# A change to a kernel

A Trainium2 kernel in raw Bass. Each change is traced through the code before it is run; then its result is given, and at the end why.

## The inputs

From the reference program:

~~~python
kernel_name = 'mk_lm_tower_d2_tok_ids256_r4_93718d'
~~~

The reference program's inputs, by name, type and shape:

~~~text
x: int32 [32, 512]
L0_tok_freq_bands: float32 [32]
L0_tok_w1: float32 [64, 128]
L0_tok_b1: float32 [128]
L0_tok_gamma: float32 [128]
L0_tok_beta: float32 [128]
L0_tok_w2: float32 [128, 64]
L0_tok_b2: float32 [64]
L0_attn_w_qkv: float32 [64, 192]
L0_attn_b_qkv: float32 [192]
L0_attn_w_proj: float32 [64, 64]
L0_attn_b_proj: float32 [64]
L0_ffn_router_w: float32 [8, 64]
L0_ffn_w1: float32 [8, 64, 64]
L0_ffn_b1: float32 [8, 64]
L0_ffn_w2: float32 [8, 64, 64]
L0_ffn_b2: float32 [8, 64]
L1_attn_Wqkv: float32 [64, 192]
L1_attn_bqkv: float32 [192]
L1_ffn_Wr: float32 [64, 8]
L1_ffn_br: float32 [8]
L1_ffn_W1: float32 [8, 64, 64]
L1_ffn_b1: float32 [8, 64]
L1_ffn_g1: float32 [8, 64]
L1_ffn_be1: float32 [8, 64]
L1_ffn_m1: float32 [8, 64]
L1_ffn_v1: float32 [8, 64]
L1_ffn_W2: float32 [8, 64, 64]
L1_ffn_b2: float32 [8, 64]
L1_ffn_g2: float32 [8, 64]
L1_ffn_be2: float32 [8, 64]
L1_ffn_m2: float32 [8, 64]
L1_ffn_v2: float32 [8, 64]
L1_ffn_Wo: float32 [8, 64, 64]
L1_ffn_bo: float32 [8, 64]
~~~

## The kernel

This version passes the check below. Parts that the changes do not touch are left out, as marked.

~~~python
from contextlib import ExitStack
import math
import numpy as np
import concourse.bass as bass
from concourse import mybir
F32 = mybir.dt.float32
F32R = mybir.dt.float32r
BF16 = mybir.dt.bfloat16
I32 = mybir.dt.int32
ALU = mybir.AluOpType
ACT = mybir.ActivationFunctionType
AX = mybir.AxisListType.X
NB, T, D = 32, 512, 64
NP = NB // 2
NQ = NB // 4
LAST = NP // 4 - 1
HID = 2 * D
NF = D // 2
NE = 8
EP = NE // 2
NH, DH = 8, 8
HL = NH // 2
ROUTES = 32
W_OUT, W_TURNED = 18, 17
KW, DIL = 31, 2
TG = T // DIL
QT = 32
NT = TG // QT
WIN = 64
LN_EPS = 1e-5
BN_EPS = 1e-3
NEG = -1.0e30
MIRROR_NORM = math.sqrt(2.0 / ((D ** -0.5 - 1.0) ** 2 + (D - 1.0) / D))
MIRROR_FIRST, MIRROR = (D ** -0.5 - 1.0) * MIRROR_NORM, D ** -0.5 * MIRROR_NORM
# ... lines 35 to 41 stand in the diff
_at = 0
for _name, _n in CONST_PARTS:
    CONST_AT[_name] = (_at, _n)
    _at += _n
CONST_COLS = _at
SECOND_CONST, THIRD_CONST = CONST_AT["cos"][0], CONST_AT["house"][0]
def constants():
    c = {}
    c["ident"] = np.eye(128)
    w = np.full(D, MIRROR)
    w[0] = MIRROR_FIRST
    c["house"] = np.kron(np.eye(2), np.eye(D) - np.outer(w, w))
# ... lines 54 to 63 stand in the diff
    c["mean128"] = np.full((128, 128), 1.0 / HID)
    t = np.arange(T)[:, None] * np.arange(NF)[None, :] % T * (2 * np.pi / T)
    dft = np.concatenate([np.cos(t), -np.sin(t)], 1)
    c["dft"] = dft.reshape(4, 128, 2 * NF).transpose(1, 0, 2).reshape(128, -1)
    step = np.float32(2.0 * np.pi / T)
    shift = (step * np.arange(T, dtype=np.float32)[None, :]) * np.arange(NF, dtype=np.float32)[:, None]
    shift = shift.astype(np.float64)
    c["cos"], c["sin"] = np.tile(np.cos(shift), (4, 1)), np.tile(np.sin(shift), (4, 1))
    c["group"] = np.kron(np.eye(4), np.ones((NF, 1)))
    c["own"] = np.tile(np.eye(NB), (4, 1))
# ... lines 74 to 98 left out
    return np.ascontiguousarray(np.concatenate([c[n] for n, _ in CONST_PARTS], 1).astype(np.float32))
class Buffers:
    pass
def allocate(nc, ctx):
    s = Buffers()
    def sb(name, shape, dt=F32):
        return ctx.enter_context(nc.sbuf_tensor(name, shape, dt))
    s.const = sb("const", [128, CONST_COLS])
# ... lines 107 to 118 left out
    s.a0_wqk = s.w_in[:, 0:256].rearrange("p (c n) -> p c n", c=2)
# ... lines 120 to 132 left out
    at = 0
# ... lines 134 to 142 left out
    s.rstd = sb("n_rstd", [128, NP // 4, T])
    s.n_sq, s.n_var, s.n_ln, s.n_rstd, s.n_z, s.n_zero, *s.n_hop = [ctx.enter_context(nc.semaphore("n_s_" + x)) for x in (
# ... lines 145 to 147 left out
    s.n_bc = [ctx.enter_context(nc.semaphore(f"n_s_bc{k}")) for k in range(4)]
# ... lines 149 to 162 left out
def const(s, name, rows=128):
    at, n = CONST_AT[name]
    return s.const[0:rows, at:at + n]
def col(s, name, k=0):
    return s.cols[:, COLS[name] + k:COLS[name] + k + 1]
def cols_of(s, name):
    return s.cols[:, COLS[name]:COLS[name] + WIDTH[name]]
# ... lines 170 to 175 stand in the diff
    for e2 in range(2):
        n = 64 * e2
        hf = slice(n, n + 64)
        for name, src in [("a0_bq", a["L0_attn_b_qkv"][0:D]), ("a0_bk", a["L0_attn_b_qkv"][D:2 * D]),
                          ("a0_bv", a["L0_attn_b_qkv"][2 * D:3 * D]), ("a0_bp", a["L0_attn_b_proj"]), ("a1_bq", a["L1_attn_bqkv"][0:D]),
# ... lines 181 to 209 left out
def prepare(nc, s, a):
    with ExitStack() as ctx:
        def sb(name, shape, dt=F32):
            return ctx.enter_context(nc.sbuf_tensor(name, shape, dt))
        def sem(name):
            return ctx.enter_context(nc.semaphore(name))
# ... lines 216 to 228 left out
        bias = sb("bias", [HID, NB])
# ... lines 230 to 232 left out
        ps = [ctx.enter_context(nc.psum_tensor(f"prep_ps{n}", [128, 512], F32)) for n in range(8)]
        p_signal, p_spec, p_phase, p_mag, p_w1, p_gram, p_bias_t, p_bias = ps
        zeroed, x_loaded, const_loaded, w1_loaded = sem("zeroed"), sem("x_loaded"), sem("const_loaded"), sem("w1_loaded")
        other_loaded = sem("other_loaded")
        dve, act, pe = sem("prep_dve"), sem("prep_act"), sem("prep_pe")
        block = ctx.enter_context(nc.Block())
# ... lines 239 to 243 left out
        others = [(col(s, "gamma"), column(a["L0_tok_gamma"])), (col(s, "beta"), column(a["L0_tok_beta"])), (s.tok_w2[:], a["L0_tok_w2"])]
# ... lines 245 to 272 left out
        def _(te):
            ident, ident32 = const(s, "ident"), const(s, "ident", NB)[:, 0:NB]
# ... lines 275 to 279 left out
            dft = const(s, "dft").rearrange("p (c n) -> p c n", c=4)
# ... lines 281 to 297 left out
        def _(ve):
# ... lines 299 to 304 left out
            group = const(s, "group").unsqueeze(1)
# ... lines 306 to 341 left out
            step(v.tensor_tensor(s.gram[:], p_gram[:, 0:128], const(s, "block"), ALU.mult))
# ... lines 343 to 381 left out
def nth(stage, pair):
    return NP * stage + pair + 1
def quad(stage, n):
    return NP // 4 * stage + n + 1
def square(nc, s, p):
    return nc.gpsimd.tensor_tensor(s.sq[p % 8][:], row(s.h, p), row(s.h, p), ALU.mult)
def variance(nc, s, n, bank, start=True, stop=True):
    at = CONST_AT["others"][0] + 6 - 2 * n
    for j in range(4):
        mm = nc.tensor.matmul(bank[32 * j:32 * j + 32, :], s.const[:, at:at + 32], s.sq[4 * (n % 2) + j][:], start=start, stop=stop, skip_group_check=True)
    return mm
def hop(sp, s, stage, tile):
    sp.dma_start(s.spread[stage, tile], s.rstd[:, tile, :]).then_inc(s.n_hop[tile], 16)
def hop_done(stage, tile):
    return 16 * (stage + 1 if tile == 0 else stage)
def spread(sp, s, stage, p, tile):
    for b in range(2):
# ... lines 399 to 405 stand in the diff
def done(n):
    return n + (1 + CREDITS)
def give_credits(eng, *semaphores):
    for sem in semaphores:
        eng.sem_inc(sem, CREDITS)
def row(t, n):
    return t[:, bass.ds(n, 1), :].rearrange("p a b -> p (a b)")
# ... lines 413 to 422 left out
        for lead, stage in stages:
# ... lines 424 to 432 left out
        for lead, stage in stages:
            if k + lead < last * unroll:
                stage(Step(turns, k + lead, unroll))
def unrolled(count, unroll, *stages):
    most = max(lead for lead, _ in stages)
    for n in range(-most, count):
        for lead, stage in stages:
            if 0 <= n + lead < count:
                stage(Step((n + lead) // unroll, (n + lead) % unroll, unroll))
# ... lines 442 to 444 left out
def turn_rows(nc, w, reflect, tmp, total, signal, waited, parts=range(4)):
# ... lines 446 to 453 left out
    if 2 in parts:
        v.wait_ge(signal, waited + 2)
        v.tensor_tensor(tmp, total.unsqueeze(2).broadcast_to([128, n, D]), wide, ALU.mult).then_inc(signal, 1)
# ... lines 457 to 459 left out
def token_features(nc, s, a, windows):
    with ExitStack() as ctx:
        def sb(name, shape, n=2, dt=F32):
            return [ctx.enter_context(nc.sbuf_tensor(f"tf_{name}{k}", shape, dt)) for k in range(n)]
        def ps(name, shape, n):
            return [ctx.enter_context(nc.psum_tensor(f"tf_{name}{k}", shape, F32)) for k in range(n)]
        def sem(name):
            return ctx.enter_context(nc.semaphore("tf_" + name))
        loads = later_loads(s, a)
        feat = [s.z[:, NP + q, :] for q in range(NQ)]
# ... lines 470 to 472 left out
        rstd = s.z[:, 14, :]
        tmp = s.z[:, NP + NQ:NP + NQ + 3, :].rearrange("p a (n d) -> p (a n) d", d=D)[:, 0:W_TURNED, :]
        split, own = sb("split", [64, T], 1, F32R)[0], sb("own", [64, NB, NF], 1, F32R)[0]
        squared, offset = sb("squared", [128, HID], 1)[0], sb("offset", [128, 1], 1)[0]
        total = sb("total", [128, W_TURNED + 2], 1)[0]
# ... lines 478 to 483 stand in the diff
        ROWS = NQ - 1
        uses = [("spread", 0), ("spread", 1)]
        for q in range(NQ):
            uses += [("out", p) for p in (2 * q - 2, 2 * q - 1) if p >= 0] + [("spread", n) for n in (q + 2,) if n < NQ]
        uses += [("out", NP - 2), ("out", NP - 1)]
        use = {what: n for n, what in enumerate(uses)}
        def bank(what):
            return p_m[use[what] % 3]
# ... lines 492 to 494 left out
        def _(sp):
            for dst, src in loads[EARLY_LOADS:]:
                sp.dma_start(dst, src, allow_slow_non_contiguous=True).then_inc(s.loaded, 16)
            sp.wait_ge(s.n_rstd, quad(0, LAST))
            hop(sp, s, 0, 0)
        @block.gpsimd
        def _(pool):
            nc.gpsimd.tensor_copy(own[:], const(s, "own", 64).unsqueeze(2).broadcast_to([64, NB, NF])).then_inc(s_own, 1)
            nc.gpsimd.tensor_tensor(bias_rows, s.bias_t[:].unsqueeze(1).broadcast_to([128, NQ, HID]),
                                    const(s, "batch").unsqueeze(2).broadcast_to([128, NQ, HID]), ALU.mult).then_inc(s_rows, 1)
# ... lines 505 to 512 left out
            for kind in range(4):
                nc.gpsimd.tensor_copy(s.winmask[:, :, kind, :], wm[:, kind, :].unsqueeze(1).broadcast_to([128, HL, WIN])).then_inc(s.n_zero, 1)
            nc.gpsimd.tensor_copy(s.ident_b[:], const(s, "ident")).then_inc(s.n_zero, 1)
            nc.gpsimd.tensor_copy(s.pick[:].rearrange("p s a b -> p (s a b)"), const(s, "pick")).then_inc(s.n_zero, 1)
            pool.wait_ge(s.n_zero, 10)
            for p in range(NP):
                pool.wait_ge(s_moved, use["out", p] + 1)
                if p >= 8:
                    pool.wait_ge(s.n_var, quad(0, p // 4 - 2))
# ... lines 522 to 526 left out
        def _(te):
            house = const(s, "house")
            nc.tensor.matmul(p_m[2][:, 0:1], house, col(s, "tok_b2"), start=True, stop=True, skip_group_check=True).then_inc(s_x, 1)
            at = CONST_AT["place"][0] + 28
            def variance_of(q):
                te.wait_ge(s_prod, q + 1)
                for j in range(4):
                    mm = nc.tensor.matmul(p_var[32 * j:32 * j + 32, :], s.const[:, at - 4 * q:at - 4 * q + 32], prod[q % 2], start=(q == 0), stop=(q == NQ - 1),
                                          skip_group_check=True)
                mm.then_inc(s_var, 1)
            for q in range(NQ):
# ... lines 538 to 540 left out
                nc.tensor.matmul(q_bank(q), s.gram[:], feat[q], start=True, stop=True, skip_group_check=True).then_inc(s_q, 1)
# ... lines 542 to 547 left out
            def spread_of(q):
                claim(("spread", q))
                nc.tensor.matmul(bank(("spread", q))[:], own[:, 4 * q:4 * q + 4, :].rearrange("p j f -> p (j f)"), split[:],
                                 start=True, stop=True, skip_group_check=True).then_inc(s_m, 1)
# ... lines 552 to 569 left out
            def token_variance(n):
                te.wait_ge(s.n_sq, nth(0, 4 * n + 3))
                variance(nc, s, n, p_var, n == 0, n == LAST).then_inc(s.n_var, 1)
# ... lines 573 to 590 left out
            nc.tensor.matmul(p_z[0][:, 0, :], house, s.w_in[:], start=True, stop=True, skip_group_check=True).then_inc(s_x, 1)
            out_of(NP - 1)
            nc.tensor.matmul(p_z[1][:, 1, 128:129], house, col(s, "a0_bp"), start=True, stop=False, skip_group_check=True)
            nc.tensor.matmul(p_z[1][:, 1, 128:129], s.a0_wp.rearrange("p b d -> p (b d)"), col(s, "a0_bv"), start=False, stop=True, skip_group_check=True)
            nc.tensor.matmul(p_z[1][:, 1, 0:128], house, s.a1_wvk.rearrange("p m d -> p (m d)"), start=True, stop=True, skip_group_check=True).then_inc(s_x, 1)
# ... lines 596 to 601 stand in the diff
            for q in range(NQ):
                if q >= 2:
                    sc.wait_ge(s_feat, q - 1)
                nc.scalar.activation(part[q % 2], const(s, "cos"), ACT.Identity, scale=s.phase[:, 0, q:q + 1]).then_inc(s_part, 1)
            sc.wait_ge(s_var, NQ)
            sc.wait_ge(s_offset, 3)
            nc.scalar.activation(rstd, p_var[:], ACT.Ln, bias=offset[:]).then_inc(s_ln, 1)
            sc.wait_ge(s_ln, 1)
            nc.scalar.activation(rstd, rstd, ACT.Exp, scale=-0.5).then_inc(s_rstd, 1)
            sc.wait_ge(s_rstd, 1)
            sc.preload_act_table_set("gelu_and_others")
            for p in range(NP):
# ... lines 614 to 616 left out
                nc.scalar.activation(g[p % 4], p_z[p % 2][:], ACT.Gelu, scale=col(s, "gamma"), bias=col(s, "beta")).then_inc(s_g, 1)
            sc.preload_act_table_set("natural_log_exp_and_others")
            sc.wait_ge(s.n_var, quad(0, LAST))
            nc.scalar.activation(s.rstd[:, 0, :], p_var[:], ACT.Ln, bias=s.eps[:]).then_inc(s.n_ln, 1)
            sc.wait_ge(s.n_ln, 1)
            nc.scalar.activation(s.rstd[:, 0, :], s.rstd[:, 0, :], ACT.Exp, scale=-0.5).then_inc(s.n_rstd, 4)
        @block.vector
        def _(ve):
# ... lines 625 to 627 left out
                v.scalar_tensor_tensor(out=feat[q], in0=const(s, "sin"), scalar=s.phase[:, 1, q:q + 1], in1=part[q % 2],
                                       op0=ALU.mult, op1=ALU.add).then_inc(s_feat, 1)
            def products(q):
                ve.wait_ge(s_q, q + 1)
# ... lines 632 to 648 left out
            v.tensor_copy(col(s, "tok_b2"), p_m[2][:, 0:1]).then_inc(s_fetched, 1)
            turn_rows(nc, s.tok_w2[:].unsqueeze(1), const(s, "reflect"), tmp[:, 0:1, :], total[:, W_TURNED:W_TURNED + 1], s_turned, 0)
            ve.wait_ge(s_rstd, 1)
            v.tensor_copy(split[:], rstd[0:64, :]).then_inc(s_split, 1)
            ve.wait_ge(s_split, 1)
            v.tensor_tensor(split[32:64, :], rstd[32:64, :], split[32:64, :].bitcast(F32), ALU.subtract).then_inc(s_split, 1)
            def scale(q):
                what = ("spread", q)
                ve.wait_ge(s_m, use[what] + 1)
                v.tensor_tensor(feat[q], bank(what)[:], feat[q], ALU.mult).then_inc(s_moved, 1)
            def tokens(p):
                what = ("out", p)
                ve.wait_ge(s_m, use[what] + 1)
                v.tensor_scalar(row(s.h, p), bank(what)[:], col(s, "tok_b2"), None, ALU.add).then_inc(s_moved, 1)
# ... lines 663 to 683 left out
            kept = const(s, "kept")
            ve.wait_ge(s_x, 2)
            v.tensor_scalar(s.w_in[:], p_z[0][:, 0, :], kept, None, ALU.mult).then_inc(s_fetched, 1)
            ve.wait_ge(s_x, 3)
            v.tensor_copy(col(s, "a0_bp"), p_z[1][:, 1, 128:129]).then_inc(s_fetched, 1)
            v.tensor_scalar(s.a1_wvk.rearrange("p m d -> p (m d)"), p_z[1][:, 1, 0:128], kept, None, ALU.mult).then_inc(s_fetched, 1)
            turn_rows(nc, s.a1_bvk[:, 0:1, :], const(s, "reflect"), tmp[:, 0:1, :], total[:, W_TURNED + 1:W_TURNED + 2], s_turned, 2 * TURNED)
            ve.wait_ge(s_x, 4)
# ... lines 692 to 697 stand in the diff
    with ExitStack() as ctx:
        def sb(name, shape, dt=F32, n=2):
            return [ctx.enter_context(nc.sbuf_tensor(f"na_{name}{k}", shape, dt)) for k in range(n)]
        def ps(name, shape, n=1):
            return [ctx.enter_context(nc.psum_tensor(f"na_{name}{k}", shape, F32)) for k in range(n)]
        def sem(name):
            return ctx.enter_context(nc.semaphore("na_" + name))
        TURNS = 2 * NP
        GROUPS = 2 * 2 * HL
        kblk = [s.z[:, NP + HL * k:NP + HL * k + HL, :].rearrange("p h (two t) -> p h two t", two=2) for k in range(2)]
        q, kk = sb("q", [128, 2, TG]), sb("k", [128, 2, TG])
        e = [s.z[:, NP + 12 + 2 * k:NP + 14 + 2 * k, :].rearrange("p a (g w) -> p (a g) w", w=WIN) for k in range(2)]
        et, rowmax = sb("et", [128, GROUPS // 2, 128]), sb("rowmax", [128, GROUPS])
        rden = sb("rden", [128, GROUPS, 2], n=1)[0]
        on = [s.z[:, NP + 8 + k, :].rearrange("p (a b c d) -> p a b c d", a=2, b=2, c=2) for k in range(2)]
        ot = [s.z[:, NP + 10 + k, :].rearrange("p (two t) -> p two t", two=2) for k in range(2)]
        p_s = ps("ps", [128, 2, HL, 2, WIN], 2)
# ... lines 715 to 720 stand in the diff
            give_credits(pool, s_blk)
            def keys_by_head(at):
# ... lines 723 to 737 stand in the diff
                if p >= 8:
                    pool.wait_ge(s.n_var, quad(1, p // 4 - 2))
                square(nc, s, p).then_inc(s.n_sq, 1)
                if p >= 4:
                    pool.wait_ge(s.n_bc[p % 4], spread_done(1, p - 4))
                    scaled(nc.gpsimd, s, p - 4).then_inc(s.n_z, 1)
            n = [0]
            def step(ins):
                ins.then_inc(s_derived, 1)
                n[0] += 1
                pool.wait_ge(s_derived, n[0])
            def derive(at):
                if at.n == 2:
                    pool.wait_ge(s.bn_ready, 4)
                    derive_norm_scale(nc, s, step)
                if at.n in (3, 4):
                    derive_norm(nc, s, step, str(at.n - 2), (slice(0, NE), slice(NE, NE + EP))[at.n - 3])
                if at.n == 5:
# ... lines 756 to 766 stand in the diff
            for n in range(NP // 4):
                sp.wait_ge(s.n_rstd, quad(1, n))
                hop(sp, s, 1, n)
                if n < NP // 4 - 1:
                    sp.wait_ge(s.n_hop[n], hop_done(1, n))
                    for p in range(4 * n, 4 * n + 4):
                        sp.wait_ge(s.n_z, nth(1, p - 4))
                        spread(sp, s, 1, p, n)
        @block.tensor
        def _(te):
            give_credits(te, s_q, s_k, s_v, s_score, s_et, s_o, s_ot, s_out)
            def keys(at):
                if at.k == 0:
                    j = at.of(2)
                    te.wait_ge(s.n_z, nth(0, j))
# ... lines 782 to 795 stand in the diff
                    window_values(at)
# ... lines 797 to 803 stand in the diff
                        te.wait_ge(s.n_rstd, quad(1, (j - 6) // 4))
                else:
                    te.wait_ge(s_qd, done(min(j + 1, NP - 1)))
                    te.wait_ge(s_h, done(j - 2))
                for t in range(NT // 2):
                    for half in range(2):
                        first = par + DIL * window_start(t + NT // 2 * half)
                        window = row(s.z, j)[:, first:first + DIL * (WIN - 1) + 1:DIL]
                        mm = nc.tensor.matmul(p_m[WIN * half:WIN * half + WIN, 128 * t:128 * t + 128], window, s.a0_wv,
                                              start=True, stop=True, skip_group_check=True)
                mm.then_inc(s_v, 1)
            def turn(at):
                if at.k == 1:
                    j = at.of(2)
                    te.wait_ge(s_on, done(at.n))
                    te.wait_ge(s_vd, done(min(2 * j + 3, TURNS - 1)))
# ... lines 820 to 825 left out
            def project(at):
                if at.k == 1:
                    j = at.of(2)
                    te.wait_ge(s_otd, done(j))
                    te.wait_ge(s_kd, done(min(j + 3, NP - 1)))
                    te.wait_ge(s_vd, done(min(2 * j + 4, TURNS - 1)))
                    nc.tensor.matmul(p_m[:], s.a0_wp.rearrange("p b d -> p (b d)"), ot[j % 2].rearrange("p a b -> p (a b)"), start=True, stop=True).then_inc(s_out, 1)
            def scores(at):
                j, par = at.of(2), at.k
                te.wait_ge(s_diff, done(2 * at.n - 1))
# ... lines 836 to 841 stand in the diff
                    kind = (0, 1, 1, 2)[c]
                    nc.tensor.matmul(p_s[b][QT * c:QT * c + QT, f], s.ident_b[r, r], s.winmask[r, :, kind:kind + 2, :],
                                     start=True, stop=False, skip_group_check=True)
                for half, c, b, f in tiles:
                    r = slice(32 * (2 * b + f), 32 * (2 * b + f) + 32)
                    t = 4 * half + c
                    w = window_start(t)
                    mm = nc.tensor.matmul(p_s[b][QT * c:QT * c + QT, f, :, half, :], q[j % 2][r, par, t * QT:t * QT + QT],
                                          kblk[j % 2][r, :, par, w:w + WIN], start=False, stop=True, skip_group_check=True)
                mm.then_inc(s_score, 1)
            def transposes(b):
                def stage(at):
# ... lines 854 to 856 left out
                        mm = nc.tensor.transpose(p_t[:, c, :], e[b][:, 2 * c:2 * c + 2, :].rearrange("p h w -> p (h w)"), const(s, "ident"))
                    mm.then_inc(s_et, 1)
                return stage
            def values(b):
                def stage(at):
                    j, par = at.of(2), at.k
# ... lines 863 to 866 left out
                    for head in range(NH):
                        at_col = (b * NH + head) * 18
                        for t in range(4):
                            mm = nc.tensor.matmul(p_o[QT * t:QT * t + QT, at_col:at_col + 18], et[b][:, head, QT * t:QT * t + QT],
                                                  v[j % 2][:, par * 4 + t, b, head, :], start=True, stop=True, skip_group_check=True)
                    mm.then_inc(s_o, 1)
                return stage
            def spreads(at):
                if at.n % 8 == 7:
                    n = at.n // 8
# ... lines 877 to 883 stand in the diff
        def _(sc):
            sc.preload_act_table_set("natural_log_exp_and_others")
            give_credits(sc, s_qd, s_kd, s_vd, s_e, s_etd, s_otd)
            sc.wait_ge(s.bn_ready, 2)
            nc.scalar.activation(s.bn_scale, s.bn_var, ACT.Ln).then_inc(s.bn_ready, 1)
            sc.wait_ge(s.bn_ready, 3)
            nc.scalar.activation(s.bn_scale, s.bn_scale, ACT.Exp, scale=-0.5).then_inc(s.bn_ready, 1)
            def fetch_queries(at):
                if at.k == 1:
# ... lines 893 to 907 stand in the diff
                    fetch_values(at)
            def fetch_values(at):
                j, par = at.of(2), at.k
                sc.wait_ge(s_v, done(at.n))
                sc.wait_ge(s_o, done(2 * (at.n - 4) + 1))
                for c in range(2):
                    hf = slice(WIN * c, WIN * c + WIN)
                    out = v[j % 2][hf, par * 4:par * 4 + 4, :, :, DH * c:DH * c + DH]
                    ins = nc.scalar.activation(out.rearrange("p t b h d -> p (t b h) d"), p_m[hf, :].rearrange("p (x d) -> p x d", d=DH), ACT.Copy)
                ins.then_inc(s_vd, 1)
            def exponential(b):
                def stage(at):
                    sc.wait_ge(s_diff, done(2 * at.n + b))
                    nc.scalar.activation(e[b], e[b], ACT.Exp, scale=float(DH) ** -0.5).then_inc(s_e, 1)
                return stage
            def fetch(b):
                def stage(at):
                    sc.wait_ge(s_et, done(2 * at.n + b))
                    sc.wait_ge(s_o, done(2 * (at.n - 1) + b))
                    nc.scalar.activation(et[b][:], p_t[:], ACT.Copy).then_inc(s_etd, 1)
                return stage
            def fetch_output(at):
                if at.k == 1:
# ... lines 931 to 933 left out
                    nc.scalar.activation(ot[j % 2].rearrange("p a b -> p (a b)"), p_m[:], ACT.Copy).then_inc(s_otd, 1)
            def deviations(at):
                if at.n % 8 == 7:
                    n = at.n // 8
                    sc.wait_ge(s.n_var, quad(1, n))
                    sc.wait_ge(s.n_z, nth(0, NP - 1))
# ... lines 940 to 950 stand in the diff
                    scored = p_s[b][:].rearrange("p f h a w -> p (f h a) w")
                    nc.vector.tensor_reduce(rowmax[b][:], scored, AX, ALU.max).then_inc(s_max, 1)
                    ve.wait_ge(s_max, done(2 * at.n + b))
                    ve.wait_ge(s_et, done(2 * (at.n - 1) + b))
                    nc.vector.tensor_tensor(e[b], scored, rowmax[b][:].unsqueeze(2).broadcast_to([128, GROUPS, WIN]), ALU.subtract).then_inc(s_diff, 1)
                return stage
            def normalise(at):
                j, par = at.of(2), at.k
# ... lines 959 to 963 left out
                nc.vector.tensor_tensor(on[j % 2][:, par].rearrange("p a b (h d) -> p (b h) a d", d=DH),
                                        o[:, :, 0:16].rearrange("p g (c d) -> p g c d", c=2),
                                        rden[:].unsqueeze(3).broadcast_to([128, GROUPS, 2, DH]), ALU.mult).then_inc(s_on, 1)
# ... lines 967 to 974 left out
def fetch_swapped(sp, s, p):
    half = [slice(0, 64), slice(64, 128)]
    for x in range(2):
        sp.dma_start(s.swapped[p % 2][half[x], :], row(s.z, p)[half[1 - x], :]).then_inc(s.n_swapped[p % 2], 16)
def mixture_of_experts(nc, s):
    with ExitStack() as ctx:
        def sb(name, shape, dt=F32, n=2):
            return [ctx.enter_context(nc.sbuf_tensor(f"me_{name}{k}", shape, dt)) for k in range(n)]
        def ps(name, shape, n=1):
            return [ctx.enter_context(nc.psum_tensor(f"me_{name}{k}", shape, F32)) for k in range(n)]
# ... lines 985 to 1000 left out
        s_zero, s_hz, s_t, s_ct, s_parts, s_w1, s_c, s_g, s_gw, s_w2, s_even, s_odd = [
            ctx.enter_context(nc.semaphore("me_" + x)) for x in ("zero", "hz", "t", "ct", "s_parts", "w1", "c", "g", "gw", "w2", "s_even", "s_odd")]
        block = ctx.enter_context(nc.Block())
# ... lines 1004 to 1015 left out
        def _(pool):
            nc.gpsimd.memset(ct_in[:], 0.0).then_inc(s_zero, 1)
            give_credits(pool, s_hz)
            def rescale(stage, p):
                pool.wait_ge(s.n_bc[p % 4], spread_done(stage, p))
                scaled(nc.gpsimd, s, p).then_inc(s.n_z, 1)
            def after(at):
# ... lines 1023 to 1031 left out
                nc.gpsimd.tensor_tensor(row(s.h, p), row(s.h, p), even[at.k][:], ALU.add).then_inc(s_hz, 1)
                pool.wait_ge(s_odd, done(p))
                pool.wait_ge(s_hz, done(2 * p))
                nc.gpsimd.tensor_tensor(row(s.h, p), row(s.h, p), odd[at.k][:], ALU.add).then_inc(s_hz, 1)
# ... lines 1036 to 1040 left out
                    nc.gpsimd.tensor_scalar(even[1][:], row(s.z, NP - 1), const(s, "kept"), None, ALU.mult).then_inc(s_hz, 1)
# ... lines 1042 to 1078 left out
                        mm = nc.tensor.transpose(p_r[:, tile * 128:tile * 128 + 128], logits_t[:, tile * 128:tile * 128 + 128], const(s, "ident"))
# ... lines 1080 to 1091 left out
                        mm = nc.tensor.transpose(p_r[:, t * 128:t * 128 + 128], ct_in[:, t, part, :, :, :].rearrange("p b j n -> p (b j n)"), const(s, "ident"))
# ... lines 1093 to 1137 left out
        def _(sc):
# ... lines 1139 to 1162 left out
            def fetch(at):
                if at.k % 8 == 0:
                    sc.wait_ge(s_t, done(at.of(8)))
                    sc.wait_ge(s_w2, done(at.n - 13))
                    nc.scalar.activation(ct_parts[at.of(8) % 2][:], p_r[:], ACT.Copy).then_inc(s_parts, 1)
# ... lines 1168 to 1184 left out
        def _(ve):
# ... lines 1186 to 1191 left out
            def router(at):
# ... lines 1193 to 1259 left out
                if at.k == 15:
                    link(21)
                    v.tensor_copy(parts[:, :, :, :, NE:2 * NE], by_place(middle))
                    for b in range(2):
                        ins = v.tensor_tensor(parts[:, :, b, :, 2 * NE:3 * NE], by_place(weights)[:, :, b], by_place(middle)[:, :, b], ALU.subtract)
# ... lines 1265 to 1285 left out
                    nc.vector.scalar_tensor_tensor(out=even[slot][:], in0=row(s.z, i), scalar=const(s, "kept"), in1=p_y[:, 0, :],
                                                   op0=ALU.mult, op1=ALU.add).then_inc(s_even, 1)
            unrolled(EP * NP, 16, (3, weigh), (2, residual), (AHEAD, router))
CHUNK = 128
CHUNKS = T // CHUNK
def decayed_attention(nc, s):
    with ExitStack() as ctx:
        def sb(name, shape, n=2):
            return [ctx.enter_context(nc.sbuf_tensor(f"da_{name}{k}", shape, F32)) for k in range(n)]
        def ps(name, shape):
            return ctx.enter_context(nc.psum_tensor("da_" + name, shape, F32))
        swapped = s.swapped
        q, kk, qd = sb("q", [128, T]), sb("k", [128, T]), sb("qd", [128, T - CHUNK])
# ... lines 1299 to 1302 left out
        s_zero, s_qk, s_qkd, s_v, s_vd, s_qd, s_s, s_sm, s_w, s_st, s_state, s_y, s_h = [
            ctx.enter_context(nc.semaphore("da_" + x)) for x in ("zero", "qk", "qkd", "v", "vd", "s_qd", "s", "s_sm", "w", "st", "state", "y", "h")]
        block = ctx.enter_context(nc.Block())
# ... lines 1306 to 1309 left out
        def _(sp):
            def fetch(at):
                if at.n >= 2:
                    sp.wait_ge(s_qk, done(at.n - 2))
                    sp.wait_ge(s.n_z, nth(2, at.n))
                    fetch_swapped(sp, s, at.n)
# ... lines 1316 to 1334 left out
            def after(at):
# ... lines 1336 to 1340 left out
        def _(pool):
# ... lines 1342 to 1350 left out
            def after(at):
# ... lines 1352 to 1370 left out
        def _(te):
# ... lines 1372 to 1388 left out
            def scores(at):
# ... lines 1390 to 1422 left out
            def after(at):
# ... lines 1424 to 1432 left out
        def _(sc):
# ... lines 1434 to 1443 left out
            def fetch(at):
                k = at.k
                sc.wait_ge(s_qk, done(at.n))
                sc.wait_ge(s_s, done(at.n - 2))
                sc.wait_ge(s_qd, done(at.n - 2))
                nc.scalar.activation(q[k][:], p_qk[:, 0, :], ACT.Identity, bias=col(s, "a1_bq"))
                nc.scalar.activation(kk[k][:], p_qk[:, 1, :], ACT.Identity, bias=col(s, "a1_bk")).then_inc(s_qkd, 1)
# ... lines 1451 to 1456 left out
            def after(at):
# ... lines 1458 to 1462 left out
        def _(ve):
            give_credits(ve, s_vd, s_sm, s_st, s_h)
            ve.sem_inc(s_state, 2 * CREDITS)
            def values(at):
# ... lines 1467 to 1470 left out
                bias = [s.a1_bvk[:, m, :].unsqueeze(1).broadcast_to([128, 2 * CHUNKS, D]) for m in range(2)]
# ... lines 1472 to 1480 left out
            def states(at):
                ve.wait_ge(s_w, done(at.n))
                ve.wait_ge(s_y, done(at.n - 1))
                for b in range(2):
                    ins = nc.vector.tensor_copy(state[half[b], 0, half[b]], p_w[half[b], 0:D])
                ins.then_inc(s_state, 1)
                for j in range(1, CHUNKS - 1):
                    ve.wait_ge(s_state, 2 * at.n + (2 * CREDITS + j))
                    for b in range(2):
                        ins = nc.vector.scalar_tensor_tensor(out=state[half[b], j, half[b]], in0=state[half[b], j - 1, half[b]], scalar=float(np.float32(ALPHA)) ** CHUNK,
# ... lines 1491 to 1497 left out
def soft_router(nc, s):
    with ExitStack() as ctx:
        def sb(name, shape):
            return ctx.enter_context(nc.sbuf_tensor("sr_" + name, shape, F32))
        def ps(name):
            return ctx.enter_context(nc.psum_tensor("sr_" + name, [128, T], F32))
        def sem(name):
            return ctx.enter_context(nc.semaphore("sr_" + name))
# ... lines 1506 to 1509 left out
        s_scale, s_shift, s_near, s_z, s_sums, s_summed, s_logits, s_link, s_exp, s_zero, s_copies, s_turned, s_by_expert, s_wide, s_weights, s_shifted = [
            sem(x) for x in ("scale", "shift", "near", "z", "sums", "summed", "logits", "link", "exp", "zero", "copies", "turned", "by_expert", "wide", "weights", "shifted")]
        block = ctx.enter_context(nc.Block())
        ENDS = range(4 * LAST, NP)
        def group(j):
# ... lines 1515 to 1525 left out
                mm = nc.tensor.matmul(p_wide[j][:], const(s, "near")[group(j), :], s.rstd[group(j), LAST, :], start=True, stop=True, skip_group_check=True)
# ... lines 1527 to 1531 left out
            nc.tensor.matmul(p_scale[:], const(s, "mean128"), s.bn_diag[:].rearrange("p e n -> p (e n)"), start=True, stop=True).then_inc(s_scale, 1)
# ... lines 1533 to 1547 left out
                mm = nc.tensor.transpose(p_sums[:, c * 128:c * 128 + 128], copies[:, c, :, :].rearrange("p j n -> p (j n)"), const(s, "ident"))
# ... lines 1549 to 1601 left out
def soft_experts(nc, s, out):
    with ExitStack() as ctx:
        def sb(name, shape, n=2):
            return [ctx.enter_context(nc.sbuf_tensor(f"se_{name}{k}", shape, F32)) for k in range(n)]
        def ps(name, shape, n=1):
            return [ctx.enter_context(nc.psum_tensor(f"se_{name}{k}", shape, F32)) for k in range(n)]
        swapped, FETCHED = s.swapped, 16 * NP
        a1, a2 = sb("a1", [128, 2, T]), sb("a2", [128, 2, T])
        odd, res, rows = sb("odd", [128, T]), sb("res", [128, T]), sb("rows", [128, 2, 4, D])
        total, along, first_of = [sb(x, [128, 4, 2]) for x in ("total", "along", "first")]
        p_1, p_2, p_y, p_t = ps("p1", [128, T], 3), ps("p2", [128, 2, T])[0], ps("py", [128, 2, T])[0], ps("pt", [128, T])[0]
        s_w1, s_a1, s_w2, s_a2, s_wo, s_shifted, s_even, s_odd, s_res, s_t, s_rows = [
            ctx.enter_context(nc.semaphore("se_" + x)) for x in (
                "w1", "s_a1", "w2", "s_a2", "wo", "shifted", "s_even", "s_odd", "s_res", "t", "s_rows")]
        s_total, s_along, s_first = [ctx.enter_context(nc.semaphore("se_" + x)) for x in ("s_total", "s_along", "s_first")]
        s_out = [ctx.enter_context(nc.semaphore(f"se_out{k}")) for k in range(2)]
        block = ctx.enter_context(nc.Block())
# ... lines 1619 to 1668 left out
                        mm = nc.tensor.transpose(p_t[:, c * 128:c * 128 + 128], res[slot][:, c::4], const(s, "ident"))
# ... lines 1670 to 1737 left out
        def _(sp):
            for x in s_out:
                sp.sem_inc(x, 16)
            def fetch(at):
                if at.n >= 2:
                    sp.wait_ge(s_w1, done(EP * at.n - (EP + 1)))
                    fetch_swapped(sp, s, at.n)
# ... lines 1745 to 1781 left out
~~~

## The check

Each version is built for the chip and then run in the instruction-level simulator with its race detector on. The run must end, and the outputs must be finite and agree with the reference within bounds. A version can fail by a data race, a semaphore race, a deadlock, NaN or inf, wrong values, a read of memory that it has not written, or a refusal by the build. The simulator fills memory that was never written with NaN and refuses most reads of bytes that still belong to an earlier tile.

## Change 1, to the kernel above

~~~diff
--- before.py
+++ after.py
@@ -35,7 +35,7 @@
 ALPHA = 0.99
 def window_start(t):
     return min(max(t * QT - KW // 2, 0), TG - WIN)
-CONST_PARTS = [("ident", 128), ("dft", 4 * 2 * NF), ("group", 4), ("block", 128), ("cos", T), ("sin", T), ("own", 32), ("place", 60), ("batch", NQ), ("house", 128), ("reflect", D), ("others", 38), ("kept", 1), ("near", 128), ("half_of", 38), ("mean128", 128),
+CONST_PARTS = [("ident", 128), ("dft", 4 * 2 * NF), ("group", 4), ("block", 128), ("cos", T), ("sin", T), ("own", 32), ("place", 60), ("batch", NQ), ("house", 128), ("reflect", D), ("others", 38), ("kept", 1), ("near", 128), ("near_first", 128), ("half_of", 38), ("mean128", 128),
                ("decay", 128), ("chunk_q", 128), ("chunk_k", 1), ("winmask", 4 * WIN), ("headmask", HL), ("vmask", 18), ("rank", NE), ("route_mean", NE),
                ("pick", 2 * EP * 128)]
 CONST_AT = {}
@@ -54,10 +54,10 @@
     c["reflect"] = np.broadcast_to(w, (128, D))
     c["others"] = np.zeros((128, 38))
     c["kept"] = (np.arange(128)[:, None] % D > 0) * 1.0
-    near = np.zeros((4, 32, 2, D))
+    near, near_first = np.zeros((4, 32, 2, D)), np.zeros((4, 32, 2, D))
     for b in range(2):
-        near[:, 2 * LAST + b, b, :] = 1.0
-    c["near"] = near.reshape(128, 128)
+        near[:, 2 * LAST + b, b, :] = near_first[:, b, b, :] = 1.0
+    c["near"], c["near_first"] = near.reshape(128, 128), near_first.reshape(128, 128)
     c["half_of"] = np.zeros((128, 38))
     c["half_of"][0:D, 6] = c["half_of"][D:, 7] = 1.0
     c["others"][1:D, 6] = c["others"][D + 1:, 7] = 1.0 / D
@@ -170,6 +170,7 @@
 def column(ap):
     return ap.rearrange("(p a) -> p a", a=1)
 EARLY_LOADS = 14
+NEAR = 2
 def later_loads(s, a):
     experts = lambda t, e: t.rearrange("p (e d) -> p e d", e=e)
     loads = []
@@ -399,7 +400,10 @@
         r = 32 * (p % 4) + 2 * (p // 4) + b
         sp.dma_start(s.bc[p % 4][64 * b:64 * b + 64, :], s.spread[stage, tile, r].partition_broadcast(D)).then_inc(s.n_bc[p % 4], 16)
 def spread_done(stage, p):
-    return 32 * (NP // 4 * stage + p // 4 + 1)
+    return 32 * (NP // 4 * stage + p // 4 + (p % 4 >= NEAR))
+def near_of(nc, s, p, bank):
+    rows = slice(32 * p, 32 * p + 32)
+    return nc.tensor.matmul(bank[:], const(s, "near_first")[rows, :], s.rstd[rows, 0, :], start=True, stop=True, skip_group_check=True)
 def scaled(eng, s, p):
     return eng.tensor_tensor(row(s.z, p), row(s.h, p), s.bc[p % 4][:], ALU.mult)
 CREDITS = 16
@@ -478,6 +482,7 @@
         p_z, p_m, p_var = ps("pz", [128, 2, T], 2), ps("pm", [128, T], 3), ps("pvar", [128, T], 1)[0]
         s_part, s_feat, s_q, s_prod, s_var, s_offset, s_ln, s_rstd, s_split, s_own, s_rows, s_x, s_turned, s_fetched = [sem(x) for x in (
             "s_part", "s_feat", "q", "s_prod", "var", "s_offset", "ln", "s_rstd", "s_split", "s_own", "s_rows", "x", "turned", "fetched")]
+        s_near = sem("s_near")
         s_m, s_moved, s_z, s_g = [sem(x) for x in ("m", "moved", "z", "s_g")]
         block = ctx.enter_context(nc.Block())
         TURNED = 4
@@ -596,6 +601,8 @@
             nc.tensor.matmul(p_z[0][:, 1, :], house, s.moe_w1[:].rearrange("p e d -> p (e d)"), start=True, stop=True, skip_group_check=True).then_inc(s_x, 1)
             token_variance(LAST)
             nc.tensor.matmul(p_z[1][:, 0, :], house, s.f1_w1[:].rearrange("p e d -> p (e d)"), start=True, stop=True, skip_group_check=True).then_inc(s_x, 1)
+            te.wait_ge(s.n_rstd, quad(0, LAST))
+            near_of(nc, s, 0, p_m[0]).then_inc(s_near, 1)
         @block.scalar
         def _(sc):
             sc.preload_act_table_set("natural_log_exp_and_others")
@@ -692,6 +699,8 @@
             v.tensor_scalar(s.moe_w1[:].rearrange("p e d -> p (e d)"), p_z[0][:, 1, :], kept, None, ALU.mult).then_inc(s_fetched, 1)
             ve.wait_ge(s_x, 5)
             v.tensor_scalar(s.f1_w1[:].rearrange("p e d -> p (e d)"), p_z[1][:, 0, :], kept, None, ALU.mult).then_inc(s_fetched, 1)
+            ve.wait_ge(s_near, 1)
+            v.tensor_tensor(row(s.z, 0), p_m[0][:], row(s.h, 0), ALU.mult).then_inc(s.n_z, 1)
 def window_buffers(nc, ctx):
     return [ctx.enter_context(nc.sbuf_tensor(f"na_v{k}", [128, NT, 2, NH, 18], F32)) for k in range(2)]
 def neighbourhood_attention(nc, s, v):
@@ -715,6 +724,8 @@
         p_t, p_o, p_m = ps("pt", [128, GROUPS // 2, 128])[0], ps("po", [128, 512])[0], ps("pm", [128, 512])[0]
         s_q, s_qd, s_k, s_kd, s_blk, s_v, s_vd, s_score, s_max, s_diff, s_e, s_et, s_etd, s_o, s_rden, s_on, s_ot, s_otd, s_out, s_h, s_derived = [
             sem(x) for x in ("q", "qd", "k", "kd", "blk", "v", "vd", "score", "max", "diff", "e", "et", "etd", "o", "rden", "on", "ot", "otd", "out", "h", "derived")]
+        s_first, s_near = sem("s_first"), sem("near")
+        p_first = p_t[:, 0:4, :].rearrange("p g c -> p (g c)")
         block = ctx.enter_context(nc.Block())
         @block.gpsimd
         def _(pool):
@@ -723,15 +734,18 @@
                 j = at.n
                 pool.wait_ge(s_kd, done(j))
                 pool.wait_ge(s_score, done(2 * j - 3))
-                for h in range(HL):
+                for h in range(HL if j > 0 else HL // 2):
                     ins = nc.gpsimd.tensor_tensor(kblk[j % 2][:, h, :, :], kk[j % 2][:],
                                                   const(s, "headmask")[:, h:h + 1].unsqueeze(2).broadcast_to([128, 2, TG]), ALU.mult)
                 ins.then_inc(s_blk, 1)
             def before(at):
                 if at.n < NP // 2:
                     for p in (2 * at.n, 2 * at.n + 1):
-                        pool.wait_ge(s.n_bc[p % 4], spread_done(0, p))
-                        scaled(nc.gpsimd, s, p).then_inc(s.n_z, 1)
+                        if p >= NEAR:
+                            if p == NEAR:
+                                pool.wait_ge(s.n_z, nth(0, NEAR - 1))
+                            pool.wait_ge(s.n_bc[p % 4], spread_done(0, p))
+                            scaled(nc.gpsimd, s, p).then_inc(s.n_z, 1)
             def after(at):
                 p = at.n
                 pool.wait_ge(s_h, done(p))
@@ -756,11 +770,17 @@
                     derive_diagonal(nc, s, step)
                 if at.n in (6, 7):
                     derive_shared(nc, s, step, at.n - 6)
-            unrolled(NP, 2, (5, before), (0, after), (4, keys_by_head), (0, derive))
+            def first_keys_by_head(at):
+                if at.n < 2:
+                    keys_by_head(at)
+            def next_keys_by_head(at):
+                if at.n >= 2:
+                    keys_by_head(at)
+            unrolled(NP, 2, (5, before), (5, first_keys_by_head), (0, after), (4, next_keys_by_head), (0, derive))
         @block.sync
         def _(sp):
             sp.wait_ge(s.n_hop[0], hop_done(0, 0))
-            for p in range(NP):
+            for p in range(NEAR, NP):
                 if p >= 4:
                     sp.wait_ge(s.n_z, nth(0, p - 4))
                 spread(sp, s, 0, p, 0)
@@ -782,14 +802,22 @@
                     te.wait_ge(s_vd, done(2 * j - 2))
                     te.wait_ge(s_otd, done(j - 3))
                     nc.tensor.matmul(p_m[:], s.a0_wqk[:, 1, :], row(s.z, j), start=True, stop=True).then_inc(s_k, 1)
+                    if j == 0:
+                        near_of(nc, s, 1, p_o).then_inc(s_near, 1)
             def queries(at):
                 if at.k == 1:
                     j = at.of(2)
+                    if j == 0:
+                        nc.tensor.matmul(p_first, s.a0_wqk[:, 0, :], row(s.z, j), start=True, stop=True).then_inc(s_q, 1)
+                        return
                     te.wait_ge(s_kd, done(j))
                     te.wait_ge(s_h, done(j - 3))
                     nc.tensor.matmul(p_m[:], s.a0_wqk[:, 0, :], row(s.z, j), start=True, stop=True).then_inc(s_q, 1)
+            def first_values(at):
+                if at.n == 0:
+                    window_values(at)
             def even_values(at):
-                if at.k == 0:
+                if at.k == 0 and at.n > 0:
                     window_values(at)
             def odd_values(at):
                 if at.k == 1:
@@ -797,7 +825,9 @@
             def window_values(at):
                 j, par = at.of(2), at.k
                 te.wait_ge(s_vd, done(at.n - 1))
-                if par == 0:
+                if at.n == 0:
+                    te.wait_ge(s_kd, done(0))
+                elif par == 0:
                     te.wait_ge(s_qd, done(j))
                     te.wait_ge(s_otd, done(j - 2))
                     if j >= 6:
@@ -836,6 +866,8 @@
                 if par == 0:
                     te.wait_ge(s_qd, done(j))
                     te.wait_ge(s_blk, done(j))
+                    if j == 0:
+                        te.wait_ge(s_first, 1)
                 tiles = [(half, c, b, f) for half in range(2) for c in range(4) for b in range(2) for f in range(2)]
                 for _, c, b, f in tiles[:16]:
                     r = slice(32 * (2 * b + f), 32 * (2 * b + f) + 32)
@@ -877,7 +909,7 @@
                     te.wait_ge(s.n_sq, nth(1, 4 * n + 3))
                     te.wait_ge(s_otd, done(min(4 * n + 4, NP - 1)))
                     variance(nc, s, n, p_m).then_inc(s.n_var, 1)
-            unrolled(TURNS, 2, (4, scores), (4, even_values), (6, queries),
+            unrolled(TURNS, 2, (4, scores), (4, even_values), (6, queries), (5, first_values),
                      (3, transposes(1)), (3, values(0)), (6, keys), (4, odd_values),
                      (3, values(1)), (4, transposes(0)), (1, project), (2, turn), (0, spreads))
         @block.scalar
@@ -893,15 +925,19 @@
                     j = at.of(2)
                     sc.wait_ge(s_q, done(j))
                     sc.wait_ge(s_score, done(2 * j - 3))
-                    nc.scalar.activation(q[j % 2][:], p_m[:].rearrange("p (t two) -> p two t", two=2), ACT.Identity, bias=col(s, "a0_bq")).then_inc(s_qd, 1)
+                    made = p_m[:] if j > 0 else p_first
+                    nc.scalar.activation(q[j % 2][:], made.rearrange("p (t two) -> p two t", two=2), ACT.Identity, bias=col(s, "a0_bq")).then_inc(s_qd, 1)
             def fetch_keys(at):
                 if at.k == 0:
                     j = at.of(2)
                     sc.wait_ge(s_k, done(j))
                     sc.wait_ge(s_blk, done(j - 2))
                     nc.scalar.activation(kk[j % 2][:], p_m[:].rearrange("p (t two) -> p two t", two=2), ACT.Identity, bias=col(s, "a0_bk")).then_inc(s_kd, 1)
+            def fetch_first_values(at):
+                if at.n == 0:
+                    fetch_values(at)
             def fetch_even_values(at):
-                if at.k == 0:
+                if at.k == 0 and at.n > 0:
                     fetch_values(at)
             def fetch_odd_values(at):
                 if at.k == 1:
@@ -940,11 +976,17 @@
                     nc.scalar.activation(s.rstd[:, n, :], p_m[:], ACT.Ln, bias=s.eps[:]).then_inc(s.n_ln, 1)
                     sc.wait_ge(s.n_ln, 2 + n)
                     nc.scalar.activation(s.rstd[:, n, :], s.rstd[:, n, :], ACT.Exp, scale=-0.5).then_inc(s.n_rstd, 1)
-            unrolled(TURNS, 2, (4, fetch_even_values), (6, fetch_queries), (3, fetch(1)), (4, exponential(0)),
+            unrolled(TURNS, 2, (4, fetch_even_values), (6, fetch_queries), (5, fetch_first_values), (3, fetch(1)), (4, exponential(0)),
                      (6, fetch_keys), (4, fetch_odd_values), (4, exponential(1)), (4, fetch(0)), (2, fetch_output), (0, deviations))
         @block.vector
         def _(ve):
             give_credits(ve, s_max, s_diff, s_rden, s_on, s_h)
+            ve.wait_ge(s_near, 1)
+            nc.vector.tensor_tensor(row(s.z, 1), p_o[:], row(s.h, 1), ALU.mult).then_inc(s.n_z, 1)
+            ve.wait_ge(s_kd, done(0))
+            for h in range(HL // 2, HL):
+                ins = nc.vector.tensor_tensor(kblk[0][:, h, :, :], kk[0][:], const(s, "headmask")[:, h:h + 1].unsqueeze(2).broadcast_to([128, 2, TG]), ALU.mult)
+            ins.then_inc(s_first, 1)
             def maximum(b):
                 def stage(at):
                     ve.wait_ge(s_score, done(at.n))
~~~

### Trace

1. The diff, hunk by hunk.
- `CONST_PARTS`: `near_first`, 128 columns, between `near` and `half_of`. This adds 512 bytes per partition.
- `constants`: fills `near_first[:, b, b, :]`.
- `NEAR = 2`.
- `spread_done`: new count for `s.n_bc`. New `near_of`: PE reads 32 rows of `near_first` and of `s.rstd[:, 0]`.
- token_features: semaphore `s_near`, a PE matmul into `p_m[0]`, a DVE multiply into `row(s.z, 0)` that increments `s.n_z`.
- neighbourhood_attention: semaphores `s_first` and `s_near`; `p_first` is a view of `p_t`.
- Pool: heads 0-1 only for j = 0, p = 0 and 1 skipped in `before`, keys 0 and 1 moved to lead 5.
- SP: `range(NEAR, NP)`.
- PE: near matmul into `p_o`, first query into `p_first`, values 0 moved to lead 5, `scores` waits for `s_first`.
- ACT: matching fetches.
- DVE: `z` row 1 from `p_o`, then heads 2-3 of `kblk[0]`.

2. Constants. `spread` uses row `r = 32*(p%4) + 2*(p//4) + b`. For p=0 the rows are 0, 1; for p=1 they are 32, 33. `near_of` takes rows `32p..32p+31` and `near_first` is 1 at local row b, columns 64b..64b+63, so output half b gets batch b's rstd. The other local rows are multiplied by 0; are they finite? `variance` writes all 32 rows of each group, and `s.eps` is added before Ln, so they are. The operands are [32,128] and [32,512] at partition 0 or 32, the output is [128,512] fp32, one bank. Legal.

3. Is `near_first` loaded when first read? It lies after `house`, where `THIRD_CONST` begins. The load lines are left out; `house`, `others` and `kept` from the same region are already used in this block. `half_of` and later parts are found by name through `CONST_AT`. An SBUF total cannot be formed; growth is 512 bytes.

4. `spread_done` with NP=16. Banks k=0,1 of `s.bc` get 3 stage-0 spreads (p=4,8,12), k=2,3 get 4.
- Stage 0, p=4: 32*(0+1+0)=32, its first spread. p=2: 32*(0+0+1)=32. p=14: 32*(3+1)=128, the fourth.
- Stage 1, p=0: 32*(4+0)=128 = 96+32. p=12: 32*7=224 = (3+4)*32. p=3: 32*5=160 = 128+32.
All exact.

5. token_features, `p_m[0]`. With 24 uses, `use % 3 == 0` last occurs at index 21, `("out", 13)`. Could DVE still read it when `near_of` writes? PE waits `n_rstd >= quad(0, LAST)` = 4, incremented by 4 at ACT's Exp. Exp follows Ln, which waits `n_var` 4, whose last matmul waits `n_sq >= 16`, and Pool squares p=15 only after `s_moved >= use["out",15]+1` = 24. Every DVE read of the bank is complete by then. The same chain covers DVE's own earlier write of `row(s.h, 0)`, so the multiply does not rely on DVE queue order, which the Trainium skill warns is not enough for a read-after-write.

6. Is `row(s.z, 0)` still used as scratch? The definitions of `part`, `prod` and `g` are left out. If `g` lies there, its last reader is PE's `out_of`, complete before `s_moved` reaches 24. If `prod` or `part` does, `s_rstd` came after all variance matmuls. `tmp` is rows 24-26, `rstd` row 14. The access is ordered. The multiply takes one PSUM and one SBUF input, allowed on VectorE.

7. `s.n_z`: DVE makes it 1 in token_features, then 2 in attention. Pool's first increment is p=2, after `pool.wait_ge(s.n_z, nth(0, NEAR - 1))` = 2. Can a wait be met by the wrong increment? Waiters for 1 (key 0, SP p=4), 2 (key 1, SP p=5) and 3 each have one possible source. Stage 1 begins after Pool's p=15, at 16. No ambiguity.

8. PE prologue, done(n)=n+17, credits 16.
- n=-6: keys(0) waits n_z 1, s_vd 15, s_otd 14; K goes to `p_m`, s_k=17; near into `p_o`, s_near=1.
- n=-5: queries j=0 go to `p_first`, s_q=17; first_values waits s_vd 16 and s_kd 17, then writes `p_m`, s_v=17.
- n=-4: scores(0) waits s_diff 16, s_qd 17, s_blk 17, s_first 1; keys(1) waits n_z 2 and s_vd done(0)=17; transposes(0).
- n=-3: scores(1); queries j=1 waits s_kd 18; transposes(1), values(0); odd values, at.n=1, wait s_vd 17 and s_qd 18.
`p_m` passes K0, V0, K1, Q1, V1, each after its fetch. V0 no longer needs s_qd because Q0 is elsewhere.

9. Does `p_first` clash with the transposes? `p_t` is 8*128 fp32, two banks; `p_first` is its first 512, one bank. ACT's read ends at s_qd 17, which PE awaits in scores(0), before transposes(0). Ordered.

10. `p_o`: DVE reads it for z row 1. PE's next write is values(0) at n=-3, after keys(1) awaited n_z 2. That value includes the DVE read. The concurrent PE, ACT and DVE accesses are to `p_t`/`p_m` and `p_o` in separate banks.

11. ACT: n=-6 fetches K0 (s_kd 17); n=-5 fetches Q0, then V0 (s_vd 17); n=-4 runs exponential(0) before fetch_keys(1). Exponential(0) needs scores(0), which needs Pool's s_blk 17, DVE's s_first and s_qd 17, none needing K1. No cycle. V0's fetch waits `s_o done(-7)` = 10, within credits.

12. Pool: n=-5 waits s_kd 17, writes heads 0-1, s_blk=17. n=-4: before(1) scales p=2,3, then first_keys(1) waits s_kd 18. That needs exponential(0), therefore DVE's first score maximum, which needs nothing more from Pool. Key 2 at PE n=-2 needs n_z 3, already produced by before(1). For j=2, next_keys runs at n=-2; j=15 at n=11, as before. Each j is taken once.

13. DVE writes heads 2, 3 into rows 18, 19 of `s.z`, disjoint from Pool's 16, 17. Is `kk[0]` safe against the j=2 fetch, which names only s_blk? It also waits `s_k done(2)`; PE's keys(2) follows scores(0), which awaited s_first. Safe. Pool's j=2 rewrite of `kblk[0]` waits `s_score done(1)`, likewise after s_first.

14. SP: p=2,3 go at once after n_hop 16; p=4 waits n_z 1, p=6 waits 3, the reader of `bc[2]`. For p=4 and 5, `bc[0]` and `bc[1]` have no stage-0 reader before. `s.rstd[:, 0]` is rewritten in `deviations` only after n_z 16, which covers near row 1.

15. No fault is found. The riskiest new access is the split write and read of `kk[0]`/`kblk[0]` by DVE, closed by `te.wait_ge(s_first, 1)` in `scores` before every later key. Next is `p_o`, closed by keys(1) waiting n_z 2. What remains open is left-out lines: the SBUF total and the scratch aliases. The forecast is a pass.

Verdict before the run: it passes the check (chance of passing: 88 in 100).

### Result

The version passed the check. It also gave the right result on a Trainium2 chip.

## Why change 1 passed

A near version failed with a semaphore race:

~~~text
SemaphoreRace: SP (I-1062) waits for semaphore $106 n_s_z >= 2, which can be met by Pool (I-831) (incremented it to 2) and also by Pool (I-831) (incremented it to 2), Pool (I-833) (incremented it to 4): on hardware the wait may pass after either.
~~~

From that version to this one:

~~~diff
--- before.py
+++ after.py
@@ -743,4 +743,6 @@
                     for p in (2 * at.n, 2 * at.n + 1):
                         if p >= NEAR:
+                            if p == NEAR:
+                                pool.wait_ge(s.n_z, nth(0, NEAR - 1))
                             pool.wait_ge(s.n_bc[p % 4], spread_done(0, p))
                             scaled(nc.gpsimd, s, p).then_inc(s.n_z, 1)
~~~

The change gives `s.n_z` two incrementing engines in stage 0. DVE raises it to 1 for row 0, then to 2 for row 1 after `ve.wait_ge(s_near, 1)`. Pool starts at p=2. A wait for `nth(0, 1)` = 2 is meant to say that row 1 is written. SP uses it before the spread of p=5, and PE's second `keys` uses it before reading `row(s.z, 1)`.

`pool.wait_ge(s.n_bc[p % 4], spread_done(0, p))` needs only 32 for p=2. SP sends that spread straight after the hop, so it does not order Pool behind DVE. The kept line, `pool.wait_ge(s.n_z, nth(0, NEAR - 1))`, makes Pool wait for 2, so its first increment is always to 3.

The near version lacks exactly that line. Its message shows Pool (I-831) taking `n_s_z` to 2, the value reserved for DVE's row 1. I-831 is likely the p=2 product and I-833 the p=3 one; the message names neither the rows nor DVE, and it lists I-831 twice. No run shows PE reading row 1 too early, and PE's `scores(0)` has waited for `s_first`, which DVE raises after writing row 1, before the second `keys`.

The rule comes from the message: an increment that could meet a wait in place of one that the wait counts must be ordered after the wait or after the increments that the wait counts. In the kernel before the change Pool alone incremented for p=0 to 15 in stage 0. The chip run passed too.

The trace in hindsight. The forecast was right. Step 7 decided it: it names both DVE increments, quotes the Pool wait and evaluates it to 2, so Pool's first increment is 3. Recounted: 24 bank uses with `("out", 13)` at index 21, `spread_done` 128 and 224, and credits giving 17 and 18 all agree. The last step ranks the `kk[0]`/`kblk[0]` split as riskiest, while the near version shows that the shared counter of step 7 was the tight place. Step 3 rested on left-out load lines and an SBUF total it could not form, and step 6 on left-out definitions of `part`, `prod` and `g`. The pass on these inputs shows that the build found space and that no fault was reported there.

To carry over. When part of a counted sequence moves to a second engine that increments the same semaphore, check that the later engine's first increment is ordered after the earlier engine's last one, or after the waits that count only the earlier engine's increments; a wait on its own data's semaphore need not give that order.
